# A change to a kernel

A Trainium2 kernel in Tile for eight cores. Each change is traced through the code before it is run; then its result is given, and at the end why.

## The inputs

From the reference program:

~~~python
kernel_name = 'mk_prb_d1_jaxref_r4_d80e76'
~~~

The reference program's inputs, by name, type and shape, before any split over the cores:

~~~text
L0_attn_x: bfloat16 [8, 1024, 256]
L0_attn_Wq: bfloat16 [256, 512]
L0_attn_Wk: bfloat16 [256, 512]
L0_attn_Wv: bfloat16 [256, 256]
L0_attn_Wo: bfloat16 [256, 256]
L0_attn_lambda_q1: bfloat16 [16]
L0_attn_lambda_k1: bfloat16 [16]
L0_attn_lambda_q2: bfloat16 [16]
L0_attn_lambda_k2: bfloat16 [16]
L0_attn_gamma: bfloat16 [256]
L0_attn_beta: bfloat16 [256]
L0_ffn_q_node_w: bfloat16 [15, 256]
L0_ffn_q_node_b: bfloat16 [15]
L0_ffn_q_w1: bfloat16 [16, 256, 64]
L0_ffn_q_b1: bfloat16 [16, 64]
L0_ffn_q_w2: bfloat16 [16, 64, 256]
L0_ffn_q_b2: bfloat16 [16, 256]
L0_ffn_k_node_w: bfloat16 [15, 256]
L0_ffn_k_node_b: bfloat16 [15]
L0_ffn_k_w1: bfloat16 [16, 256, 64]
L0_ffn_k_b1: bfloat16 [16, 64]
L0_ffn_k_w2: bfloat16 [16, 64, 256]
L0_ffn_k_b2: bfloat16 [16, 256]
L0_ffn_v_node_w: bfloat16 [15, 256]
L0_ffn_v_node_b: bfloat16 [15]
L0_ffn_v_w1: bfloat16 [16, 256, 64]
L0_ffn_v_b1: bfloat16 [16, 64]
L0_ffn_v_w2: bfloat16 [16, 64, 256]
L0_ffn_v_b2: bfloat16 [16, 256]
~~~

## The kernel

This version passes the check below. Parts that the changes do not touch are left out, as marked.

~~~python
import math
from itertools import chain
import concourse.bass as bass
from concourse import mybir
from concourse.masks import make_identity
_SH = (("core_a", "core_b", "hbm"), None, None)
def input_shard_spec():
    return {"L0_attn_x": _SH}
BF = mybir.dt.bfloat16
F32 = mybir.dt.float32
OP = mybir.AluOpType
AF = mybir.ActivationFunctionType
AX = mybir.AxisListType
P = 128
BIG = float(2.0**100)
LAMBDA_INIT = 0.8 - 0.6 * math.exp(-0.3 * 11)
ATTN_SCALE = 0.25
SAFE = 68.0
CYCLE_PE_NS = 1500.0
def kernel(tc, ins, outs):
    nc = tc.nc
    from contextlib import ExitStack
    with ExitStack() as ctx:
        _body(ctx, tc, nc, ins, outs[0])
def _body(ctx, tc, nc, ins, out):
    V, S, G, T = nc.vector, nc.scalar, nc.gpsimd, nc.tensor
    const = ctx.enter_context(tc.sbuf_pool(name="const", bufs=1))
    hp = ctx.enter_context(tc.sbuf_pool(name="hid", bufs=1))
    wk = ctx.enter_context(tc.sbuf_pool(name="work", bufs=2))
    pp = ctx.enter_context(tc.sbuf_pool(name="probs", bufs=10))
    psS = ctx.enter_context(tc.psum_pool(name="psS", bufs=3))
    psF = ctx.enter_context(tc.psum_pool(name="psF", bufs=2))
    def A(k):
        t = ins["L0_" + k]
        return t[tuple(slice(None) for _ in t.shape)]
    xr = const.tile([P, 8, 256], BF, name="xr")
    xv = A("attn_x")[0].rearrange("(p t) d -> p t d", t=8)
    wq = hp.tile([P, 2, 512], BF, name="wq", offset=40960)
    wkk = hp.tile([P, 2, 512], BF, name="wkk", offset=43008)
# ... lines 40 to 43 left out
    ident = const.tile([P, P], BF, name="ident")
    make_identity(nc, ident[:])
    wv = const.tile([P, 2, 256], BF, name="wv")
    wo = const.tile([P, 2, 256], BF, name="wo")
    nc.sync.dma_start(out=wv[:], in_=A("attn_Wv").rearrange("(ko p) m -> p ko m", p=P))
    nodes = const.tile([45, 256], BF, name="nodes")
    nbB = const.tile([P, 45], BF, name="nbB")
    lamv = const.tile([P, 4, 16], BF, name="lamv")
    for f, p in enumerate("kvq"):
        nc.sync.dma_start(out=nodes[15 * f : 15 * f + 15, :], in_=A(f"ffn_{p}_node_w"))
        nc.sync.dma_start(out=nbB[:, 15 * f : 15 * f + 15], in_=A(f"ffn_{p}_node_b").partition_broadcast(P))
    for n, k in enumerate(("lambda_q1", "lambda_k1", "lambda_q2", "lambda_k2")):
        nc.sync.dma_start(out=lamv[:, n, :], in_=A("attn_" + k).partition_broadcast(P))
    w1, w2, b2x, lx = {}, {}, {}, {}
    for f, p in enumerate("kvq"):
        w1[f] = const.tile([P, 2, 16, 64], BF, name=f"w1{p}")
        b2x[f] = const.tile([96, 256], BF, name=f"b2x{p}")
        lx[f] = const.tile([96, 1024], BF, name=f"lx{p}")
        G.memset(b2x[f][:], 0.0)
        G.memset(lx[f][:], 0.0)
        for ko in range(2):
            nc.sync.dma_start(
                out=w1[f][:, ko, :, :],
                in_=A(f"ffn_{p}_w1")[:, ko * P : (ko + 1) * P, :].rearrange("l p h -> p l h"),
            )
        if f == 1:
            w2[f] = const.tile([P, 8, 256], BF, name=f"w2{p}")
            nc.sync.dma_start(
                out=w2[f][:], in_=A(f"ffn_{p}_w2").rearrange("l h d -> (l h) d").rearrange("(m p) d -> p m d", p=P)
            )
        for r in range(2):
            nc.sync.dma_start(out=b2x[f][32 * f + 16 * r : 32 * f + 16 * r + 16, :], in_=A(f"ffn_{p}_b2"))
    gam = const.tile([P, 256], BF, name="gam")
    bet = const.tile([P, 256], BF, name="bet")
    nc.sync.dma_start(out=wo[:], in_=A("attn_Wo").rearrange("(ko p) m -> p ko m", p=P))
    nc.sync.dma_start(out=gam[:], in_=A("attn_gamma").partition_broadcast(P))
    nc.sync.dma_start(out=bet[:], in_=A("attn_beta").partition_broadcast(P))
    ones = const.tile([P, P], BF, name="ones")
    G.memset(ones[:], 1.0)
    I32 = mybir.dt.int32
    evn = const.tile([P, 2], F32, name="evn")
    id4 = ident[:].rearrange("p (j c) -> p j c", c=32)
    for s in range(2):
        V.tensor_reduce(out=evn[:, s : s + 1], in_=id4[:, :, 16 * s : 16 * s + 16], axis=AX.XY, op=OP.add)
    def rsqrt(out_, var, n, tag):
        v = wk.tile([P, n], F32, name=f"rv{tag}")
        w = wk.tile([P, n], F32, name=f"rw{tag}")
        V.tensor_scalar(out=v[:], in0=var, scalar1=1e-5, scalar2=None, op0=OP.add)
        V.tensor_scalar(out=out_.bitcast(I32), in0=v[:].bitcast(I32), scalar1=1, scalar2=None, op0=OP.logical_shift_right)
        V.tensor_scalar(out=out_.bitcast(I32), in0=out_.bitcast(I32), scalar1=-1.0, scalar2=1597463007.0, op0=OP.mult, op1=OP.add)
        for _ in range(3):
            V.scalar_tensor_tensor(out=w[:], in0=out_, scalar=-0.5, in1=out_, op0=OP.mult, op1=OP.mult)
            V.tensor_tensor(out=w[:], in0=w[:], in1=v[:], op=OP.mult)
            V.scalar_tensor_tensor(out=out_, in0=w[:], scalar=1.5, in1=out_, op0=OP.add, op1=OP.mult)
        return v
    def rsqrt1(out_, var):
        v = wk.tile([P, 1], F32, name="rv1")
        hv_ = wk.tile([P, 1], F32, name="rh1")
        w = wk.tile([P, 1], F32, name="rw1")
        V.tensor_scalar(out=v[:], in0=var, scalar1=1e-5, scalar2=None, op0=OP.add)
        V.tensor_scalar(out=hv_[:], in0=var, scalar1=1e-5, scalar2=-0.5, op0=OP.add, op1=OP.mult)
        V.tensor_scalar(out=out_.bitcast(I32), in0=v[:].bitcast(I32), scalar1=1, scalar2=None, op0=OP.logical_shift_right)
        V.tensor_scalar(out=out_.bitcast(I32), in0=out_.bitcast(I32), scalar1=-1.0, scalar2=1597463007.0, op0=OP.mult, op1=OP.add)
        for _ in range(3):
            V.scalar_tensor_tensor(out=w[:], in0=out_, scalar=hv_[:], in1=out_, op0=OP.mult, op1=OP.mult)
            V.scalar_tensor_tensor(out=out_, in0=w[:], scalar=1.5, in1=out_, op0=OP.add, op1=OP.mult)
    st = const.tile([P, 8, 6], F32, name="st")
    mv = const.tile([P, 8, 2], F32, name="mv")
    rstd = const.tile([P, 8], F32, name="rstd")
    std = const.tile([P, 8], F32, name="std")
    nmr = const.tile([P, 8], F32, name="nmr")
    xn = hp.tile([P, 8, 256], BF, name="xn", offset=32768)
    xT = const.tile([P, 2, 1024], BF, name="xT")
    xnT = const.tile([P, 2, 1024], BF, name="xnT")
    def ln_half(h):
        t4 = slice(4 * h, 4 * h + 4)
        for t in range(4 * h, 4 * h + 4):
            V.bn_stats(out=st[:, t, :], in_=xr[:, t, :])
        for t in range(4 * h, 4 * h + 4):
            V.bn_aggr(out=mv[:, t, :], in_=st[:, t, :])
        v = rsqrt(rstd[:, t4], mv[:, t4, 1], 4, "a")
        V.scalar_tensor_tensor(out=nmr[:, t4], in0=mv[:, t4, 0], scalar=-1.0, in1=rstd[:, t4], op0=OP.mult, op1=OP.mult)
        for t in range(4 * h, 4 * h + 4):
            if t % 2 == 0 and h == 0:
                S.activation(out=xn[:, t, :], in_=xr[:, t, :], func=AF.Identity, scale=rstd[:, t : t + 1], bias=nmr[:, t : t + 1])
            else:
                V.tensor_scalar(
                    out=xn[:, t, :], in0=xr[:, t, :], scalar1=mv[:, t, 0:1], scalar2=rstd[:, t : t + 1],
                    op0=OP.subtract, op1=OP.mult,
                )
        V.tensor_tensor(out=std[:, t4], in0=v[:], in1=rstd[:, t4], op=OP.mult)
    def tr_half(src, dst, h):
        ps = psF.tile([P, 2, 512], BF, name="F")
        for t in range(4):
            for ko in range(2):
                T.transpose(ps[:, ko, t * P : (t + 1) * P], src[:, 4 * h + t, ko * P : (ko + 1) * P], ident[:])
        V.tensor_copy(out=dst[:, :, h * 512 : (h + 1) * 512], in_=ps[:])
    QT = [const.tile([P, 4, 1024], BF, name=f"QT{s}") for s in range(2)]
    KT = const.tile([P, 4, 1024], BF, name="KT")
    Vx = const.tile([P, 8, 16, 17], BF, name="Vx")
    qm = const.tile([P, 4, 2], F32, name="qm")
    km = const.tile([P, 4], F32, name="km")
    def proj_mm(w, i, h):
        ps = psF.tile([P, 512], F32, name="F")
        for ko in range(2):
            T.matmul(ps[:], w[:, ko, i * P : (i + 1) * P], xnT[:, ko, h * 512 : (h + 1) * 512], start=ko == 0, stop=ko == 1)
        return ps
    def proj_k(i, h, eng=None):
        ps = proj_mm(wkk, i, h)
        dst = KT[:, i, h * 512 : (h + 1) * 512]
        if eng is S:
            S.activation(out=dst, in_=ps[:], func=AF.Copy)
        else:
            V.tensor_copy(out=dst, in_=ps[:])
    def proj_q0(h):
        ps = proj_mm(wq, 0, h)
        sl = slice(h * 512, (h + 1) * 512)
        V.tensor_scalar(out=QT[0][:, 0, sl], in0=ps[:], scalar1=evn[:, 0:1], scalar2=None, op0=OP.mult)
        if h == 0:
            S.activation(out=QT[1][:, 0, sl], in_=ps[:], func=AF.Copy, scale=evn[:, 1:2])
        else:
            V.tensor_scalar(out=QT[1][:, 0, sl], in0=ps[:], scalar1=evn[:, 1:2], scalar2=None, op0=OP.mult)
    def proj_q(i, h):
        ps = proj_mm(wq, i, h)
        sl = slice(h * 512, (h + 1) * 512)
        qu = wk.tile([P, 512], BF, name="qu")
        V.tensor_copy(out=qu[:], in_=ps[:])
        for s in range(2):
            G.tensor_scalar(out=QT[s][:, i, sl], in0=qu[:], scalar1=evn[:, s : s + 1], scalar2=1.0, op0=OP.mult, op1=OP.mult)
        V.tensor_reduce(out=qm[:, i, h : h + 1], in_=qu[:], axis=AX.X, op=OP.max, apply_absolute_value=True)
    def proj_bg(i, h):
        proj_k(i, h)
        yield 540
        proj_q(i, h)
        yield 540
    bad = const.tile([P, 1], F32, name="bad")
    badi = const.tile([P, 1], I32, name="badi")
    attn_fb = const.tile([P, 8, 256], BF, name="attn_fb")
    G.memset(attn_fb[:], 0.0)
    grp = const.tile([P, 8], F32, name="grp")
    def score_bound():
        V.tensor_reduce(out=grp[:], in_=ident[:].rearrange("p (g c) -> p g c", c=16), axis=AX.X, op=OP.add)
        for s in range(2):
            V.tensor_reduce(out=qm[:, 0, s : s + 1], in_=QT[s][:, 0, :], axis=AX.X, op=OP.max, apply_absolute_value=True)
            yield 50
        for i in range(4):
            V.tensor_reduce(out=km[:, i : i + 1], in_=KT[:, i, :], axis=AX.X, op=OP.max, apply_absolute_value=True)
            yield 50
        qx = wk.tile([P, 4], F32, name="qx", bufs=1)
        V.tensor_tensor(out=qx[:], in0=qm[:, :, 0], in1=qm[:, :, 1], op=OP.max)
        V.tensor_tensor(out=qx[:], in0=qx[:], in1=km[:], op=OP.mult)
        px = wk.tile([P, 4, 8], BF, name="px", bufs=1)
        V.tensor_tensor(
            out=px[:], in0=qx[:].unsqueeze(2).to_broadcast([P, 4, 8]), in1=grp[:].unsqueeze(1).to_broadcast([P, 4, 8]), op=OP.mult
        )
        yield 200
        ps = psF.tile([P, 512], F32, name="F")
        T.matmul(ps[:, 0:32], ones[:], px[:].rearrange("p a b -> p (a b)"), start=True, stop=True)
        V.tensor_reduce(out=bad[:], in_=ps[:, 0:32], axis=AX.X, op=OP.max)
        V.tensor_scalar(out=bad[:], in0=bad[:], scalar1=SAFE / ATTN_SCALE, scalar2=None, op0=OP.is_gt)
        V.tensor_copy(out=badi[:], in_=bad[:])
        yield 50
    def fallback():
        flag = nc.values_load(badi[0:1, 0:1], min_val=0, max_val=1)
        with tc.If(flag > 0):
            with tc.For_i(0, 8, hint_engines=()) as t, tc.For_i(0, 4, hint_engines=()) as i, tc.For_i(0, 4, hint_engines=()) as j:
                for s in range(2):
                    qh = wk.tile([P, P], BF, name="qh")
                    V.tensor_tensor(
                        out=qh[:], in0=QT[s][:, bass.ds(i, 1), bass.ds(t * P, P)].rearrange("p a b -> p (a b)"),
                        in1=grp[:, bass.ds(j * 2 + s, 1)].to_broadcast([P, P]), op=OP.mult,
                    )
                    m2 = wk.tile([P, 2], F32, name="fm2")
                    s2 = wk.tile([P, 2], F32, name="fs2")
                    nm = wk.tile([P, 1], F32, name="nm")
                    pf = wk.tile([P, 1024], BF, name="pf")
                    ssum = wk.tile([P, 1], F32, name="ssum")
                    for done in range(2):
                        for h in range(2):
                            sl = slice(h * 512, (h + 1) * 512)
                            ps = psF.tile([P, 512], F32, name="F")
                            T.matmul(ps[:], qh[:], KT[:, bass.ds(i, 1), sl].rearrange("p a b -> p (a b)"), start=True, stop=True)
                            if not done:
                                V.tensor_reduce(out=m2[:, h : h + 1], in_=ps[:], axis=AX.X, op=OP.max)
                            else:
                                S.activation(out=pf[:, sl], in_=ps[:], func=AF.Exp, bias=nm[:], scale=ATTN_SCALE, accum_out=s2[:, h : h + 1])
                        if not done:
                            V.tensor_tensor(out=nm[:], in0=m2[:, 0:1], in1=m2[:, 1:2], op=OP.max)
                            V.tensor_scalar(out=nm[:], in0=nm[:], scalar1=-ATTN_SCALE, scalar2=None, op0=OP.mult)
                    V.tensor_tensor(out=ssum[:], in0=s2[:, 0:1], in1=s2[:, 1:2], op=OP.add)
                    V.reciprocal(out=ssum[:], in_=ssum[:])
                    if s == 1:
                        V.tensor_tensor(out=ssum[:], in0=ssum[:], in1=lam[:], op=OP.mult)
                    pt = psF.tile([P, 8, P], BF, name="F")
                    for kt in range(8):
                        T.transpose(pt[:, kt, :], pf[:, kt * P : (kt + 1) * P], ident[:])
                    ptS = wk.tile([P, 8, P], BF, name="ptS")
                    V.tensor_copy(out=ptS[:], in_=pt[:])
                    po = psF.tile([P, 512], F32, name="F")
                    for kt in range(8):
                        T.matmul(
                            po[:, 0:16], ptS[:, kt, :], Vx[:, kt, bass.ds(i * 4 + j, 1), 0:16].rearrange("p a b -> p (a b)"),
                            start=kt == 0, stop=kt == 7,
                        )
                    of = wk.tile([P, 16], F32, name=f"of{s}")
                    V.tensor_scalar(out=of[:], in0=po[:, 0:16], scalar1=ssum[:], scalar2=None, op0=OP.mult)
                    if s == 0:
                        of0 = of
                V.tensor_tensor(
                    out=attn_fb[:, bass.ds(t, 1), bass.ds(i * 64 + j * 16, 16)],
                    in0=of0[:].unsqueeze(1), in1=of[:].unsqueeze(1), op=OP.subtract,
                )
    def guard(t0, n, c0, c1):
        V.copy_predicated(
            out=attn[:, t0 : t0 + n, c0:c1], mask=badi[:].unsqueeze(2).to_broadcast([P, n, c1 - c0]), data=attn_fb[:, t0 : t0 + n, c0:c1]
        )
    lam = const.tile([P, 1], F32, name="lam")
    ones3 = const.tile([P, 3, 96], BF, name="ones3")
    G.memset(ones3[:], 0.0)
    for f in range(3):
        G.memset(ones3[:, f, 32 * f : 32 * f + 32], 1.0)
    RB = const.tile([96, P], BF, name="RB")
    def small_consts():
        id3 = ident[0:96, 0:96].rearrange("p (f c) -> p f c", c=32)
        rbm = wk.tile([96, 1], F32, name="rbm", bufs=1)
        V.tensor_reduce(out=rbm[:], in_=id3[:, 0, 21:24], axis=AX.X, op=OP.add)
        V.tensor_scalar(out=RB[:], in0=ones[0:96, :], scalar1=rbm[:], scalar2=None, op0=OP.mult)
        lp = wk.tile([P, 2, 16], F32, name="lp", bufs=1)
        ls = wk.tile([P, 2], F32, name="ls", bufs=1)
        le = wk.tile([P, 2], F32, name="le", bufs=1)
        lv = lamv[:].rearrange("p (a b) d -> p a b d", b=2)
        V.tensor_tensor(out=lp[:], in0=lv[:, :, 0, :], in1=lv[:, :, 1, :], op=OP.mult)
        V.tensor_reduce(out=ls[:], in_=lp[:], axis=AX.X, op=OP.add)
        S.activation(out=le[:], in_=ls[:], func=AF.Exp)
        V.tensor_tensor(out=lam[:], in0=le[:, 0:1], in1=le[:, 1:2], op=OP.subtract)
        V.tensor_scalar(out=lam[:], in0=lam[:], scalar1=LAMBDA_INIT, scalar2=None, op0=OP.add)
    def proj_v(kt2):
        ps = psF.tile([P, 2, 256], F32, name="F")
        for a in range(2):
            kt = 2 * kt2 + a
            for ko in range(2):
                T.matmul(ps[:, a, :], xnT[:, ko, kt * P : (kt + 1) * P], wv[:, ko, :], start=(a == 0 and ko == 0), stop=ko == 1, skip_group_check=True)
        V.tensor_copy(
            out=Vx[:, 2 * kt2 : 2 * kt2 + 2, :, 0:16], in_=ps[:].rearrange("p a (h d) -> p a h d", d=16)
        )
        yield 550
    nwT = const.tile([P, 2, 45], BF, name="nwT")
    cN = const.tile([P, 45], F32, name="cN")
    E = hp.tile([P, 24, 32], BF, name="E", offset=16384)
    E2 = hp.tile([P, 24, 32], BF, name="E2", offset=18432)
    ET = const.tile([96, 1024], BF, name="ET")
    E2T = const.tile([96, 1024], BF, name="E2T")
    rb = const.tile([P, 1024], F32, name="rb")
    negm = const.tile([P, 8], F32, name="negm")
    pc = const.tile([P, 7, 8], BF, name="pc")
    tf = const.tile([P, 8], F32, name="tf")
    def pieces(src, dst_idx):
        cur = src
        for n, d in enumerate(dst_idx):
            V.tensor_copy(out=pc[:, d, :], in_=cur)
            if n + 1 < len(dst_idx):
                V.tensor_tensor(out=tf[:], in0=cur, in1=pc[:, d, :], op=OP.subtract)
                cur = tf[:]
    def prep_ffn():
        G.memset(E[:], 0.0)
        V.tensor_scalar(out=negm[:], in0=mv[:, :, 0], scalar1=-1.0, scalar2=None, op0=OP.mult)
        ps = psF.tile([P, 2, 512], BF, name="F")
        for ko in range(2):
            T.transpose(ps[:, ko, 0:45], nodes[:, ko * P : (ko + 1) * P], ident[0:45, 0:45])
        V.tensor_copy(out=nwT[:], in_=ps[:, :, 0:45])
        yield 300
        ps = psF.tile([P, 512], F32, name="F")
        for t in range(8):
            for ko in range(2):
                T.matmul(ps[:, t * 45 : (t + 1) * 45], xT[:, ko, t * P : (t + 1) * P], nwT[:, ko, :], start=(t == 0 and ko == 0), stop=ko == 1, skip_group_check=True)
        for ko in range(2):
            T.matmul(ps[:, 400:445], ones[:], nwT[:, ko, :], start=False, stop=ko == 1, skip_group_check=True)
        V.tensor_copy(out=cN[:], in_=ps[:, 400:445])
        s1 = hp.tile([P, 8, 45], F32, name="s1", offset=0)
        s2 = hp.tile([P, 8, 45], F32, name="s2", offset=2048)
        b8 = lambda a: a.unsqueeze(1).to_broadcast([P, 8, 45])
        b45 = lambda a: a.unsqueeze(2).to_broadcast([P, 8, 45])
        V.tensor_tensor(out=s1[:], in0=b8(nbB[:]), in1=b45(std[:]), op=OP.mult)
        V.tensor_tensor(out=s2[:], in0=b8(cN[:]), in1=b45(negm[:]), op=OP.mult)
        V.tensor_tensor(out=s1[:], in0=s1[:], in1=s2[:], op=OP.add)
        V.tensor_tensor(out=s2[:], in0=ps[:, 0:360].rearrange("p (t n) -> p t n", n=45), in1=s1[:], op=OP.add)
        bits = hp.tile([P, 24, 15], F32, name="bits", offset=4096)
        V.tensor_scalar(
            out=bits[:], in0=s2[:].rearrange("p t (f n) -> p (t f) n", n=15), scalar1=0.0, scalar2=None, op0=OP.is_ge
        )
        prev = None
        for lv_ in range(4):
            n = 1 << lv_
            cur = hp.tile([P, 24, n, 2], F32, name=f"pl{lv_}", offset=6144 + 2048 * lv_)
            bl = bits[:, :, n - 1 : 2 * n - 1]
            if prev is None:
                V.tensor_copy(out=cur[:, :, :, 1], in_=bl)
                V.tensor_scalar(out=cur[:, :, :, 0], in0=bl, scalar1=-1.0, scalar2=1.0, op0=OP.mult, op1=OP.add)
            else:
                pv = prev[:].rearrange("p g a b -> p g (a b)")
                V.tensor_tensor(out=cur[:, :, :, 1], in0=pv, in1=bl, op=OP.mult)
# ... lines 345 to 347 left out
        pieces(std[:], [0, 1])
        pieces(negm[:], [2, 3])
        pieces(rstd[:], [4, 5, 6])
        V.tensor_scalar(out=E[:, :, 0:16], in0=sel, scalar1=-1.0, scalar2=None, op0=OP.add)
        E4 = E[:].rearrange("p (t f) c -> p t f c", f=3)
        for col, d in ((16, 0), (17, 1), (18, 2), (19, 2), (20, 3), (21, 4), (22, 5), (23, 6)):
            V.tensor_copy(out=E4[:, :, :, col], in_=pc[:, d, :].unsqueeze(2).to_broadcast([P, 8, 3]))
        sel4 = sel.rearrange("p (t f) l -> p t (f l)", f=3)
# ... lines 356 to 365 left out
        for src, dst in ((E, ET), (E2, E2T)):
            ps = psF.tile([P, 1024], BF, name="F")
# ... lines 368 to 371 left out
        for h in range(2):
            ps = psF.tile([P, 512], F32, name="F")
# ... lines 374 to 376 left out
    chs = hp.tile([96, 1024], BF, name="chs", offset=36864)
    cls_ = hp.tile([96, 1024], BF, name="cls", offset=38912)
    def prep_lx():
# ... lines 380 to 390 left out
        for h in range(2):
            ps = psF.tile([P, 512], F32, name="F")
# ... lines 393 to 406 left out
    FR = mybir.dt.float32r
    hid, hv = [], []
    def alloc_hidden(f):
        if f == 1:
            hv.extend(hp.tile([P, 1024], BF, name=f"hv{m}", offset=2048 * m) for m in range(8))
        else:
            hid[:] = [hp.tile([P, 1024], FR, name=f"hid{f}{m}", offset=4096 * m) for m in range(8)]
    w2f = {}
    def w2_wide(f):
        w2f[f] = const.tile([P, 8, 256], FR, name="w2f")
        G.dma_start(
            out=w2f[f][:], in_=A("ffn_%s_w2" % "kvq"[f]).rearrange("l h d -> (l h) d").rearrange("(m p) d -> p m d", p=P)
        )
    def ffn_hidden(f):
        alloc_hidden(f)
        for m in range(8):
            if f == 2 and m == 3:
                yield "fallback"
            for h in range(2):
                sl = slice(h * 512, (h + 1) * 512)
                ps = psF.tile([P, 512], F32, name="F")
# ... lines 428 to 436 left out
    qk_hi = {f: [const.tile([P, 1024], BF, name=f"qk{f}h{d}") for d in range(2)] for f in (0, 2)}
    qk_lo = {f: [const.tile([P, 1024], BF, name=f"qk{f}l{d}") for d in range(2)] for f in (0, 2)}
    def ffn_out_t(f):
        for d in range(2):
            for h in range(2):
                sl = slice(h * 512, (h + 1) * 512)
                ps = psF.tile([P, 512], F32, name="F")
                T.matmul(ps[:], b2x[f][:, d * P : (d + 1) * P], E2T[:, sl], start=True, stop=False)
                for m in range(8):
                    T.matmul(ps[:], w2f[f][:, m, d * P : (d + 1) * P], hid[m][:, sl], start=False, stop=m == 7)
                    if m == 3:
                        yield 1150
                qf = wk.tile([P, 512], F32, name="hf", bufs=2)
                if f == 0:
                    V.scalar_tensor_tensor(out=qf[:], in0=ps[:], scalar=1.0 / 16.0, in1=rb[:, sl], op0=OP.mult, op1=OP.mult)
                else:
                    V.tensor_copy(out=qf[:], in_=ps[:])
                G.tensor_copy(out=qk_hi[f][d][:, sl], in_=qf[:])
                G.tensor_tensor(out=qk_lo[f][d][:, sl], in0=qf[:], in1=qk_hi[f][d][:, sl], op=OP.subtract)
                yield 1150
    vvb = []
    def ffn_out_v(f):
        vvb.append(hp.tile([P, 8, 256], BF, name="vv", offset=40960))
        vv = vvb[0]
        for kt in range(8):
            ps = psF.tile([P, 512], F32, name="F")
            ts_ = slice(kt * P, (kt + 1) * P)
            T.matmul(ps[:, 0:256], E2T[:, ts_], b2x[f][:], start=True, stop=False)
            for m in range(8):
                T.matmul(ps[:, 0:256], hv[m][:, ts_], w2[f][:, m, :], start=False, stop=m == 7)
            V.tensor_scalar(out=vv[:, kt, :], in0=ps[:, 0:256], scalar1=rstd[:, kt : kt + 1], scalar2=None, op0=OP.mult)
            yield 1200
    xb = const.tile([P, 8, 256], F32, name="xb")
    fa = {}
    def fa_scores(t, h):
        ts_ = slice(t * P, (t + 1) * P)
        sl = slice(h * 512, (h + 1) * 512)
        if h == 0:
            fa[t] = {"sc": hp.tile([P, 1024], F32, name=f"sc{t}", offset=16384 + 4096 * (t % 2)), "mx": wk.tile([P, 2], F32, name="mx")}
        ps = psF.tile([P, 512], F32, name="F")
        n = 0
        for a, b in ((qk_hi, qk_hi), (qk_hi, qk_lo), (qk_lo, qk_hi)):
            for d in range(2):
                T.matmul(ps[:], a[2][d][:, ts_], b[0][d][:, sl], start=n == 0, stop=n == 5)
                n += 1
        V.tensor_scalar(
            out=fa[t]["sc"][:, sl], in0=ps[:], scalar1=1.0, scalar2=None, op0=OP.mult, op1=OP.max, accum_out=fa[t]["mx"][:, h : h + 1]
        )
        if h == 1:
            nm = wk.tile([P, 1], F32, name="nm")
            V.tensor_tensor(out=nm[:], in0=fa[t]["mx"][:, 0:1], in1=fa[t]["mx"][:, 1:2], op=OP.max)
            V.scalar_tensor_tensor(out=nm[:], in0=nm[:], scalar=-1.0, in1=rstd[:, t : t + 1], op0=OP.mult, op1=OP.mult)
            pf = fa[t]["pf"] = wk.tile([P, 1024], BF, name="pf")
            ssum = fa[t]["ssum"] = wk.tile([P, 1], F32, name="fsum", bufs=4)
            S.activation(out=pf[:], in_=fa[t]["sc"][:], func=AF.Exp, bias=nm[:], scale=rstd[:, t : t + 1], accum_out=ssum[:])
        return 1600
    def fa_pt(t):
        pt = psF.tile([P, 8, P], BF, name="F")
        for kt in range(8):
            T.transpose(pt[:, kt, :], fa[t]["pf"][:, kt * P : (kt + 1) * P], ident[:])
        fa[t]["ptS"] = wk.tile([P, 8, P], BF, name="ptS")
        V.tensor_copy(out=fa[t]["ptS"][:], in_=pt[:])
        V.reciprocal(out=fa[t]["ssum"][:], in_=fa[t]["ssum"][:])
        return 550
    def fa_pv(t):
        po = psF.tile([P, 512], F32, name="F")
        for kt in range(8):
            T.matmul(po[:, 0:256], fa[t]["ptS"][:, kt, :], vvb[0][:, kt, :], start=kt == 0, stop=kt == 7)
        V.scalar_tensor_tensor(out=xb[:, t, :], in0=po[:, 0:256], scalar=fa[t]["ssum"][:], in1=xb[:, t, :], op0=OP.mult, op1=OP.add)
        ffn_done[0] = t + 1
        return 1080
    attn = hp.tile([P, 8, 256], BF, name="attn", offset=32768)
    keep = {}
    def qk(u, k0):
        q0, w, i, s = u
        g = 512 // w
        tiles = []
        pss = [psS.tile([P, 2, 512], F32, name="S") for _ in range(2)]
        for a in range(g):
            kt = k0 + a
            for j in range(4):
                r = slice(32 * j, 32 * j + 32)
                T.matmul(
                    pss[j // 2][:, j % 2, a * w : (a + 1) * w], KT[r, i, kt * P : (kt + 1) * P], QT[s][r, i, q0 : q0 + w],
                    start=True, stop=True,
                )
        for jp in range(2):
            pt = pp.tile([P, 2, 512], BF, name="P")
            S.activation(out=pt[:], in_=pss[jp][:], func=AF.Exp, scale=ATTN_SCALE)
            tiles.append(pt)
        return tiles
    def av_piece(u, k0, tiles, first, last):
        q0, w, i, s = u
        nq = w // P
        g = 512 // w
        if first:
            keep["ps"] = psF.tile([P, nq, 4, 17], F32, name="F")
        ps = keep["ps"]
        for a in range(g):
            for j in range(4):
                for qt in range(nq):
                    T.matmul(
                        ps[:, qt, j, :], tiles[j // 2][:, j % 2, a * w + qt * P : a * w + (qt + 1) * P], Vx[:, k0 + a, 4 * i + j, :],
                        start=first and a == 0 and j == 0 and qt == 0, stop=last and a == g - 1, skip_group_check=True,
                    )
        if not last:
            return
        ktend = k0 + g
        src = ps[:]
        if w == 512:
            if ktend == 4:
                keep["part"] = wk.tile([P, 4, 4, 17], F32, name="part")
                V.tensor_copy(out=keep["part"][:], in_=ps[:])
                return
            tot = wk.tile([P, 4, 4, 17], F32, name="tot", bufs=1)
            V.tensor_tensor(out=tot[:], in0=ps[:], in1=keep["part"][:], op=OP.add)
            src = tot[:]
        r = wk.tile([P, nq, 4], F32, name="rcp")
        V.reciprocal(out=r[:], in_=src[:, :, :, 16])
        if s == 1:
            V.tensor_scalar(out=r[:], in0=r[:], scalar1=lam[:], scalar2=None, op0=OP.mult)
        o = wk.tile([P, nq, 4, 16], F32, name=f"o{s}")
        V.tensor_tensor(out=o[:], in0=src[:, :, :, 0:16], in1=r[:].unsqueeze(3).to_broadcast([P, nq, 4, 16]), op=OP.mult)
        if s == 0:
            keep["o0"] = o
        else:
            t0 = q0 // P
            V.tensor_tensor(
                out=attn[:, t0 : t0 + nq, 64 * i : 64 * i + 64].rearrange("p t (h d) -> p t h d", d=16),
                in0=keep["o0"][:], in1=o[:], op=OP.subtract,
            )
            if q0 > 0:
                guard(t0, nq, 64 * i, 64 * i + 64)
    yt = {}
    def final(q0, w):
        t0, n = q0 // P, w // P
        y = yt[q0] = hp.tile([P, n, 256], BF, name=f"y{q0}", offset=36864 + 2 * 256 * t0)
        if q0 == 0:
            guard(0, n, 0, 256)
        aT = wk.tile([P, 2, n, P], BF, name="aT", bufs=1)
        ps = psF.tile([P, 2, n, P], BF, name="F")
# ... lines 578 to 580 left out
        V.tensor_copy(out=aT[:], in_=ps[:])
        yield 140 * n
        for qp in range(0, n, 2):
            m = min(2, n - qp)
            ps = psF.tile([P, 2, 256], F32, name="F")
            for a in range(m):
                for ko in range(2):
                    T.matmul(ps[:, a, :], aT[:, ko, qp + a, :], wo[:, ko, :], start=(a == 0 and ko == 0), stop=ko == 1, skip_group_check=True)
            s2 = wk.tile([P, 2, 6], F32, name="st2")
            m2 = wk.tile([P, 2, 2], F32, name="mv2")
            yn = wk.tile([P, 2, 256], F32, name="yn", bufs=1)
            for a in range(m):
                V.bn_stats(out=s2[:, a, :], in_=ps[:, a, :])
                V.bn_aggr(out=m2[:, a, :], in_=s2[:, a, :])
            for a in range(m):
                V.scalar_tensor_tensor(
                    out=yn[:, a, :], in0=ps[:, a, :], scalar=m2[:, a, 0:1], in1=gam[:], op0=OP.subtract, op1=OP.mult
                )
            yield 900 * m
            l2 = wk.tile([P, 2], F32, name="l2")
            if m == 1:
                rsqrt1(l2[:, 0:1], m2[:, 0, 1:2])
            else:
                rsqrt(l2[:], m2[:, :, 1], 2, "b")
            for a in range(m):
                V.scalar_tensor_tensor(
                    out=y[:, qp + a, :], in0=yn[:, a, :], scalar=l2[:, a : a + 1], in1=xb[:, t0 + qp + a, :], op0=OP.mult, op1=OP.add
                )
            yield 300 * m
    def send(q0, w):
        t0, n = q0 // P, w // P
        ev = hp.tile([P, 8, n * 256], BF, name=f"ev{q0}", offset=2048 * (t0 * 2 if t0 == 0 else {4: 0, 6: 4, 7: 6}[t0]))
        with tc.collective(replica_groups=[list(range(8))], shared_outs=[ev[:]], sems=1) as cc:
            (recv,) = cc.sems
            cc.remote_dma_broadcast_einops(
                ev[:], yt[q0][:].rearrange("p t d -> p (t d)"), remote_sem=recv, repeat="R p f -> S p R f"
            )
            cc.wait_inc(recv, 16, acquire=[ev[:]])
        ov = out[:, :, :].rearrange("r (p t) d -> p r t d", t=8)[:, :, t0 : t0 + n, :]
        last = t0 + n == 8
        for r in range(0, 8, 4):
            for t in range(n):
                eng = nc.scalar if last and r else nc.sync
                eng.dma_start(
                    out=ov[:, r : r + 4, t, :], in_=ev[:, r : r + 4, t * 256 : (t + 1) * 256]
                )
    def run(g):
        for _ in g:
            pass
    with tc.manual_schedule(engines={mybir.EngineType.PE}):
        ln_half(0)
        tr_half(xn, xnT, 0)
        proj_q0(0)
        proj_k(0, 0, S)
        ln_half(1)
        G.memset(Vx[:], 1.0)
        chunks = [(0, 512), (512, 256), (768, 128), (896, 128)]
        ffn_done = [0]
        def background():
            tr_half(xn, xnT, 1)
            yield 700
            yield from proj_v(0)
            proj_k(0, 1)
            yield 540
            for k in range(1, 4):
                yield from proj_v(k)
            small_consts()
            yield from proj_bg(1, 0)
            proj_k(1, 1)
            yield 540
            for h in range(2):
                tr_half(xr, xT, h)
                yield 700
            for t in range(8):
                G.tensor_tensor(out=xb[:, t, :], in0=xr[:, t, :], in1=bet[:], op=OP.add)
            yield from prep_ffn()
            yield from prep_lx()
            yield from proj_bg(2, 0)
            proj_k(2, 1)
            yield 540
            w2_wide(0)
            yield from ffn_hidden(0)
            yield from proj_bg(3, 0)
            proj_k(3, 1)
            yield 540
            proj_q0(1)
            yield 540
            for i in range(1, 4):
                proj_q(i, 1)
                yield 540
            yield from ffn_out_t(0)
            yield from score_bound()
            yield from ffn_hidden(2)
            yield from ffn_out_t(2)
            yield from ffn_hidden(1)
            yield from ffn_out_v(1)
            for t in range(10):
                if t < 8:
                    yield fa_scores(t, 0)
                if t >= 2:
                    yield fa_pv(t - 2)
                if t < 8:
                    yield fa_scores(t, 1)
                if 1 <= t <= 8:
                    yield fa_pt(t - 1)
                if t == 6:
                    yield from finish(chunks[0])
        def finish(ch):
            yield from final(*ch)
            send(*ch)
        work = []
        for q0, w in chunks:
            for i in range(4):
                for s in range(2):
                    for k0 in range(0, 8, 512 // w):
                        work.append(((q0, w, i, s), k0))
        bg = background()
        credit = 0.0
        spent = [0.0]
        pieces_q = []
        group = []
        after = []
        want = []
        def take(budget):
            used = 0.0
            while used < budget:
                d = next(bg, None)
                if d is None:
                    return used
                if d == "fallback":
                    want.append(d)
                    continue
                used += d
                spent[0] += d
            return used
        for c, (u, k0) in enumerate(work):
            q0, w, i, s = u
            tiles = qk(u, k0)
            if want and not pieces_q:
                want.clear()
                fallback()
                w2_wide(2)
            credit += CYCLE_PE_NS
            if pieces_q:
                credit -= take(min(credit, 500)) if credit > 0 else 0
                for _ in range(2):
                    if pieces_q:
                        av_piece(*pieces_q.pop(0))
                        credit -= 420
            credit -= take(credit) if credit > 0 else 0
            group.append((u, k0, tiles))
            g = 512 // w
            if k0 + g == 8 or (w == 512 and k0 == 3):
                for n, (uu, kk, tt) in enumerate(group):
                    pieces_q.append((uu, kk, tt, n == 0, n == len(group) - 1))
                group = []
            if i == 3 and s == 1 and k0 + g == 8 and q0 > 0:
                after.append((q0, w))
            elif after and not pieces_q and after[0][0] + after[0][1] <= ffn_done[0] * P and not (c % 2):
                bg = chain(finish(after.pop(0)), bg)
        print("bg total", spent[0], sum(1 for _ in bg))
        while pieces_q:
            av_piece(*pieces_q.pop(0))
        for ch in after:
            run(finish(ch))
~~~

## The check

Each version is built for the chip and then run in the instruction-level simulator with its race detector on. The run must end, and the outputs must be finite and agree with the reference within bounds. A version can fail by a data race, a semaphore race, a deadlock, NaN or inf, wrong values, a read of memory that it has not written, or a refusal by the build. The simulator fills memory that was never written with NaN and refuses most reads of bytes that still belong to an earlier tile. Tile gives a tile its slot at its first write; tiles of one tag take their slots in the order in which the code first writes them, while other ready work may be reordered; a deadlock over slots is found when the kernel is built.

## Change 1, to the kernel above

~~~diff
--- before.py
+++ after.py
@@ -16,7 +16,7 @@
 LAMBDA_INIT = 0.8 - 0.6 * math.exp(-0.3 * 11)
 ATTN_SCALE = 0.25
 SAFE = 68.0
-CYCLE_PE_NS = 1500.0
+CYCLE_PE_NS = 1480.0
 def kernel(tc, ins, outs):
     nc = tc.nc
     from contextlib import ExitStack
@@ -59,8 +59,6 @@
         w1[f] = const.tile([P, 2, 16, 64], BF, name=f"w1{p}")
         b2x[f] = const.tile([96, 256], BF, name=f"b2x{p}")
         lx[f] = const.tile([96, 1024], BF, name=f"lx{p}")
-        G.memset(b2x[f][:], 0.0)
-        G.memset(lx[f][:], 0.0)
         for ko in range(2):
             nc.sync.dma_start(
                 out=w1[f][:, ko, :, :],
@@ -71,8 +69,6 @@
             nc.sync.dma_start(
                 out=w2[f][:], in_=A(f"ffn_{p}_w2").rearrange("l h d -> (l h) d").rearrange("(m p) d -> p m d", p=P)
             )
-        for r in range(2):
-            nc.sync.dma_start(out=b2x[f][32 * f + 16 * r : 32 * f + 16 * r + 16, :], in_=A(f"ffn_{p}_b2"))
     gam = const.tile([P, 256], BF, name="gam")
     bet = const.tile([P, 256], BF, name="bet")
     nc.sync.dma_start(out=wo[:], in_=A("attn_Wo").rearrange("(ko p) m -> p ko m", p=P))
@@ -80,6 +76,8 @@
     nc.sync.dma_start(out=bet[:], in_=A("attn_beta").partition_broadcast(P))
     ones = const.tile([P, P], BF, name="ones")
     G.memset(ones[:], 1.0)
+    mhalf = const.tile([P, 8], F32, name="mhalf")
+    G.memset(mhalf[:], -0.5)
     I32 = mybir.dt.int32
     evn = const.tile([P, 2], F32, name="evn")
     id4 = ident[:].rearrange("p (j c) -> p j c", c=32)
@@ -87,26 +85,9 @@
         V.tensor_reduce(out=evn[:, s : s + 1], in_=id4[:, :, 16 * s : 16 * s + 16], axis=AX.XY, op=OP.add)
     def rsqrt(out_, var, n, tag):
         v = wk.tile([P, n], F32, name=f"rv{tag}")
-        w = wk.tile([P, n], F32, name=f"rw{tag}")
         V.tensor_scalar(out=v[:], in0=var, scalar1=1e-5, scalar2=None, op0=OP.add)
-        V.tensor_scalar(out=out_.bitcast(I32), in0=v[:].bitcast(I32), scalar1=1, scalar2=None, op0=OP.logical_shift_right)
-        V.tensor_scalar(out=out_.bitcast(I32), in0=out_.bitcast(I32), scalar1=-1.0, scalar2=1597463007.0, op0=OP.mult, op1=OP.add)
-        for _ in range(3):
-            V.scalar_tensor_tensor(out=w[:], in0=out_, scalar=-0.5, in1=out_, op0=OP.mult, op1=OP.mult)
-            V.tensor_tensor(out=w[:], in0=w[:], in1=v[:], op=OP.mult)
-            V.scalar_tensor_tensor(out=out_, in0=w[:], scalar=1.5, in1=out_, op0=OP.add, op1=OP.mult)
+        G.tensor_tensor(out=out_, in0=v[:], in1=mhalf[:, 0:n], op=OP.pow)
         return v
-    def rsqrt1(out_, var):
-        v = wk.tile([P, 1], F32, name="rv1")
-        hv_ = wk.tile([P, 1], F32, name="rh1")
-        w = wk.tile([P, 1], F32, name="rw1")
-        V.tensor_scalar(out=v[:], in0=var, scalar1=1e-5, scalar2=None, op0=OP.add)
-        V.tensor_scalar(out=hv_[:], in0=var, scalar1=1e-5, scalar2=-0.5, op0=OP.add, op1=OP.mult)
-        V.tensor_scalar(out=out_.bitcast(I32), in0=v[:].bitcast(I32), scalar1=1, scalar2=None, op0=OP.logical_shift_right)
-        V.tensor_scalar(out=out_.bitcast(I32), in0=out_.bitcast(I32), scalar1=-1.0, scalar2=1597463007.0, op0=OP.mult, op1=OP.add)
-        for _ in range(3):
-            V.scalar_tensor_tensor(out=w[:], in0=out_, scalar=hv_[:], in1=out_, op0=OP.mult, op1=OP.mult)
-            V.scalar_tensor_tensor(out=out_, in0=w[:], scalar=1.5, in1=out_, op0=OP.add, op1=OP.mult)
     st = const.tile([P, 8, 6], F32, name="st")
     mv = const.tile([P, 8, 2], F32, name="mv")
     rstd = const.tile([P, 8], F32, name="rstd")
@@ -115,14 +96,18 @@
     xn = hp.tile([P, 8, 256], BF, name="xn", offset=32768)
     xT = const.tile([P, 2, 1024], BF, name="xT")
     xnT = const.tile([P, 2, 1024], BF, name="xnT")
-    def ln_half(h):
-        t4 = slice(4 * h, 4 * h + 4)
-        for t in range(4 * h, 4 * h + 4):
+    epsv = {}
+    def ln_stats(h, ts_):
+        for t in ts_:
             V.bn_stats(out=st[:, t, :], in_=xr[:, t, :])
         for t in range(4 * h, 4 * h + 4):
             V.bn_aggr(out=mv[:, t, :], in_=st[:, t, :])
-        v = rsqrt(rstd[:, t4], mv[:, t4, 1], 4, "a")
-        V.scalar_tensor_tensor(out=nmr[:, t4], in0=mv[:, t4, 0], scalar=-1.0, in1=rstd[:, t4], op0=OP.mult, op1=OP.mult)
+        t4 = slice(4 * h, 4 * h + 4)
+        epsv[h] = rsqrt(rstd[:, t4], mv[:, t4, 1], 4, "a")
+    def ln_apply(h):
+        t4 = slice(4 * h, 4 * h + 4)
+        if h == 0:
+            V.scalar_tensor_tensor(out=nmr[:, t4], in0=mv[:, t4, 0], scalar=-1.0, in1=rstd[:, t4], op0=OP.mult, op1=OP.mult)
         for t in range(4 * h, 4 * h + 4):
             if t % 2 == 0 and h == 0:
                 S.activation(out=xn[:, t, :], in_=xr[:, t, :], func=AF.Identity, scale=rstd[:, t : t + 1], bias=nmr[:, t : t + 1])
@@ -131,7 +116,9 @@
                     out=xn[:, t, :], in0=xr[:, t, :], scalar1=mv[:, t, 0:1], scalar2=rstd[:, t : t + 1],
                     op0=OP.subtract, op1=OP.mult,
                 )
-        V.tensor_tensor(out=std[:, t4], in0=v[:], in1=rstd[:, t4], op=OP.mult)
+    def ln_std(h):
+        t4 = slice(4 * h, 4 * h + 4)
+        V.tensor_tensor(out=std[:, t4], in0=epsv[h][:], in1=rstd[:, t4], op=OP.mult)
     def tr_half(src, dst, h):
         ps = psF.tile([P, 2, 512], BF, name="F")
         for t in range(4):
@@ -159,10 +146,7 @@
         ps = proj_mm(wq, 0, h)
         sl = slice(h * 512, (h + 1) * 512)
         V.tensor_scalar(out=QT[0][:, 0, sl], in0=ps[:], scalar1=evn[:, 0:1], scalar2=None, op0=OP.mult)
-        if h == 0:
-            S.activation(out=QT[1][:, 0, sl], in_=ps[:], func=AF.Copy, scale=evn[:, 1:2])
-        else:
-            V.tensor_scalar(out=QT[1][:, 0, sl], in0=ps[:], scalar1=evn[:, 1:2], scalar2=None, op0=OP.mult)
+        V.tensor_scalar(out=QT[1][:, 0, sl], in0=ps[:], scalar1=evn[:, 1:2], scalar2=None, op0=OP.mult)
     def proj_q(i, h):
         ps = proj_mm(wq, i, h)
         sl = slice(h * 512, (h + 1) * 512)
@@ -179,7 +163,6 @@
     bad = const.tile([P, 1], F32, name="bad")
     badi = const.tile([P, 1], I32, name="badi")
     attn_fb = const.tile([P, 8, 256], BF, name="attn_fb")
-    G.memset(attn_fb[:], 0.0)
     grp = const.tile([P, 8], F32, name="grp")
     def score_bound():
         V.tensor_reduce(out=grp[:], in_=ident[:].rearrange("p (g c) -> p g c", c=16), axis=AX.X, op=OP.add)
@@ -259,9 +242,6 @@
         )
     lam = const.tile([P, 1], F32, name="lam")
     ones3 = const.tile([P, 3, 96], BF, name="ones3")
-    G.memset(ones3[:], 0.0)
-    for f in range(3):
-        G.memset(ones3[:, f, 32 * f : 32 * f + 32], 1.0)
     RB = const.tile([96, P], BF, name="RB")
     def small_consts():
         id3 = ident[0:96, 0:96].rearrange("p (f c) -> p f c", c=32)
@@ -305,7 +285,6 @@
                 V.tensor_tensor(out=tf[:], in0=cur, in1=pc[:, d, :], op=OP.subtract)
                 cur = tf[:]
     def prep_ffn():
-        G.memset(E[:], 0.0)
         V.tensor_scalar(out=negm[:], in0=mv[:, :, 0], scalar1=-1.0, scalar2=None, op0=OP.mult)
         ps = psF.tile([P, 2, 512], BF, name="F")
         for ko in range(2):
@@ -319,6 +298,9 @@
         for ko in range(2):
             T.matmul(ps[:, 400:445], ones[:], nwT[:, ko, :], start=False, stop=ko == 1, skip_group_check=True)
         V.tensor_copy(out=cN[:], in_=ps[:, 400:445])
+        raw = hp.tile([P, 8, 45], F32, name="raw", offset=20480)
+        V.tensor_copy(out=raw[:], in_=ps[:, 0:360].rearrange("p (t n) -> p t n", n=45))
+        yield 900
         s1 = hp.tile([P, 8, 45], F32, name="s1", offset=0)
         s2 = hp.tile([P, 8, 45], F32, name="s2", offset=2048)
         b8 = lambda a: a.unsqueeze(1).to_broadcast([P, 8, 45])
@@ -326,13 +308,16 @@
         V.tensor_tensor(out=s1[:], in0=b8(nbB[:]), in1=b45(std[:]), op=OP.mult)
         V.tensor_tensor(out=s2[:], in0=b8(cN[:]), in1=b45(negm[:]), op=OP.mult)
         V.tensor_tensor(out=s1[:], in0=s1[:], in1=s2[:], op=OP.add)
-        V.tensor_tensor(out=s2[:], in0=ps[:, 0:360].rearrange("p (t n) -> p t n", n=45), in1=s1[:], op=OP.add)
+        V.tensor_tensor(out=s2[:], in0=raw[:], in1=s1[:], op=OP.add)
         bits = hp.tile([P, 24, 15], F32, name="bits", offset=4096)
         V.tensor_scalar(
             out=bits[:], in0=s2[:].rearrange("p t (f n) -> p (t f) n", n=15), scalar1=0.0, scalar2=None, op0=OP.is_ge
         )
+        yield 700
         prev = None
         for lv_ in range(4):
+            if lv_ == 3:
+                yield 700
             n = 1 << lv_
             cur = hp.tile([P, 24, n, 2], F32, name=f"pl{lv_}", offset=6144 + 2048 * lv_)
             bl = bits[:, :, n - 1 : 2 * n - 1]
@@ -345,6 +330,7 @@
                 V.tensor_tensor(out=cur[:, :, :, 0], in0=pv, in1=cur[:, :, :, 1], op=OP.subtract)
             prev = cur
         sel = prev[:].rearrange("p g a b -> p g (a b)")
+        yield 700
         pieces(std[:], [0, 1])
         pieces(negm[:], [2, 3])
         pieces(rstd[:], [4, 5, 6])
@@ -352,6 +338,7 @@
         E4 = E[:].rearrange("p (t f) c -> p t f c", f=3)
         for col, d in ((16, 0), (17, 1), (18, 2), (19, 2), (20, 3), (21, 4), (22, 5), (23, 6)):
             V.tensor_copy(out=E4[:, :, :, col], in_=pc[:, d, :].unsqueeze(2).to_broadcast([P, 8, 3]))
+        yield 700
         sel4 = sel.rearrange("p (t f) l -> p t (f l)", f=3)
         E24 = E2[:].rearrange("p (t f) c -> p t f c", f=3)
         for r in range(2):
@@ -444,8 +431,8 @@
                 T.matmul(ps[:], b2x[f][:, d * P : (d + 1) * P], E2T[:, sl], start=True, stop=False)
                 for m in range(8):
                     T.matmul(ps[:], w2f[f][:, m, d * P : (d + 1) * P], hid[m][:, sl], start=False, stop=m == 7)
-                    if m == 3:
-                        yield 1150
+                    if m in (1, 4):
+                        yield 800
                 qf = wk.tile([P, 512], F32, name="hf", bufs=2)
                 if f == 0:
                     V.scalar_tensor_tensor(out=qf[:], in0=ps[:], scalar=1.0 / 16.0, in1=rb[:, sl], op0=OP.mult, op1=OP.mult)
@@ -453,7 +440,7 @@
                     V.tensor_copy(out=qf[:], in_=ps[:])
                 G.tensor_copy(out=qk_hi[f][d][:, sl], in_=qf[:])
                 G.tensor_tensor(out=qk_lo[f][d][:, sl], in0=qf[:], in1=qk_hi[f][d][:, sl], op=OP.subtract)
-                yield 1150
+                yield 800
     vvb = []
     def ffn_out_v(f):
         vvb.append(hp.tile([P, 8, 256], BF, name="vv", offset=40960))
@@ -479,6 +466,8 @@
             for d in range(2):
                 T.matmul(ps[:], a[2][d][:, ts_], b[0][d][:, sl], start=n == 0, stop=n == 5)
                 n += 1
+                if n == 3:
+                    yield 800
         V.tensor_scalar(
             out=fa[t]["sc"][:, sl], in0=ps[:], scalar1=1.0, scalar2=None, op0=OP.mult, op1=OP.max, accum_out=fa[t]["mx"][:, h : h + 1]
         )
@@ -489,7 +478,7 @@
             pf = fa[t]["pf"] = wk.tile([P, 1024], BF, name="pf")
             ssum = fa[t]["ssum"] = wk.tile([P, 1], F32, name="fsum", bufs=4)
             S.activation(out=pf[:], in_=fa[t]["sc"][:], func=AF.Exp, bias=nm[:], scale=rstd[:, t : t + 1], accum_out=ssum[:])
-        return 1600
+        yield 800
     def fa_pt(t):
         pt = psF.tile([P, 8, P], BF, name="F")
         for kt in range(8):
@@ -592,16 +581,13 @@
             for a in range(m):
                 V.bn_stats(out=s2[:, a, :], in_=ps[:, a, :])
                 V.bn_aggr(out=m2[:, a, :], in_=s2[:, a, :])
+            l2 = wk.tile([P, 2], F32, name="l2")
+            rsqrt(l2[:, 0:m], m2[:, 0:m, 1], m, f"b{m}")
             for a in range(m):
                 V.scalar_tensor_tensor(
                     out=yn[:, a, :], in0=ps[:, a, :], scalar=m2[:, a, 0:1], in1=gam[:], op0=OP.subtract, op1=OP.mult
                 )
-            yield 900 * m
-            l2 = wk.tile([P, 2], F32, name="l2")
-            if m == 1:
-                rsqrt1(l2[:, 0:1], m2[:, 0, 1:2])
-            else:
-                rsqrt(l2[:], m2[:, :, 1], 2, "b")
+            yield 600 * m
             for a in range(m):
                 V.scalar_tensor_tensor(
                     out=y[:, qp + a, :], in0=yn[:, a, :], scalar=l2[:, a : a + 1], in1=xb[:, t0 + qp + a, :], op0=OP.mult, op1=OP.add
@@ -627,16 +613,32 @@
     def run(g):
         for _ in g:
             pass
-    with tc.manual_schedule(engines={mybir.EngineType.PE}):
-        ln_half(0)
+    def pool_init():
+        G.memset(Vx[:, :, :, 16:17], 1.0)
+        G.memset(E[:], 0.0)
+        G.memset(ones3[:], 0.0)
+        for f in range(3):
+            G.memset(ones3[:, f, 32 * f : 32 * f + 32], 1.0)
+        for f, p in enumerate("kvq"):
+            G.memset(lx[f][:], 0.0)
+            G.memset(b2x[f][:], 0.0)
+            for r in range(2):
+                nc.sync.dma_start(out=b2x[f][32 * f + 16 * r : 32 * f + 16 * r + 16, :], in_=A(f"ffn_{p}_b2"))
+        G.memset(attn_fb[:], 0.0)
+    with tc.manual_schedule(engines={mybir.EngineType.PE, mybir.EngineType.DVE, mybir.EngineType.Pool}):
+        ln_stats(0, [0, 1, 2, 3])
+        V.bn_stats(out=st[:, 4, :], in_=xr[:, 4, :])
+        V.bn_stats(out=st[:, 5, :], in_=xr[:, 5, :])
+        ln_apply(0)
         tr_half(xn, xnT, 0)
+        proj_k(0, 0, S)
         proj_q0(0)
-        proj_k(0, 0, S)
-        ln_half(1)
-        G.memset(Vx[:], 1.0)
+        pool_init()
         chunks = [(0, 512), (512, 256), (768, 128), (896, 128)]
         ffn_done = [0]
         def background():
+            ln_stats(1, [6, 7])
+            ln_apply(1)
             tr_half(xn, xnT, 1)
             yield 700
             yield from proj_v(0)
@@ -645,6 +647,8 @@
             for k in range(1, 4):
                 yield from proj_v(k)
             small_consts()
+            for h in range(2):
+                ln_std(h)
             yield from proj_bg(1, 0)
             proj_k(1, 1)
             yield 540
@@ -676,15 +680,13 @@
             yield from ffn_out_v(1)
             for t in range(10):
                 if t < 8:
-                    yield fa_scores(t, 0)
+                    yield from fa_scores(t, 0)
                 if t >= 2:
                     yield fa_pv(t - 2)
                 if t < 8:
-                    yield fa_scores(t, 1)
+                    yield from fa_scores(t, 1)
                 if 1 <= t <= 8:
                     yield fa_pt(t - 1)
-                if t == 6:
-                    yield from finish(chunks[0])
         def finish(ch):
             yield from final(*ch)
             send(*ch)
@@ -697,10 +699,9 @@
         bg = background()
         credit = 0.0
         spent = [0.0]
-        pieces_q = []
+        bursts = []
         group = []
         after = []
-        want = []
         def take(budget):
             used = 0.0
             while used < budget:
@@ -708,7 +709,8 @@
                 if d is None:
                     return used
                 if d == "fallback":
-                    want.append(d)
+                    fallback()
+                    w2_wide(2)
                     continue
                 used += d
                 spent[0] += d
@@ -716,30 +718,29 @@
         for c, (u, k0) in enumerate(work):
             q0, w, i, s = u
             tiles = qk(u, k0)
-            if want and not pieces_q:
-                want.clear()
-                fallback()
-                w2_wide(2)
             credit += CYCLE_PE_NS
-            if pieces_q:
-                credit -= take(min(credit, 500)) if credit > 0 else 0
-                for _ in range(2):
-                    if pieces_q:
-                        av_piece(*pieces_q.pop(0))
-                        credit -= 420
-            credit -= take(credit) if credit > 0 else 0
+            burst = bursts[0] if bursts and bursts[0][0] <= c else None
+            if burst:
+                bursts.pop(0)
+                for n, (uu, kk, tt) in enumerate(burst[1]):
+                    av_piece(uu, kk, tt, n == 0, n == len(burst[1]) - 1)
+                    credit -= 420
+                uu, kk, _ = burst[1][-1]
+                if uu[2] == 3 and uu[3] == 1 and kk + 512 // uu[1] == 8:
+                    after.append((uu[0], uu[1]))
+            if credit > 0 and not (burst and len(burst[1]) > 2):
+                if after and after[0][0] + after[0][1] <= ffn_done[0] * P:
+                    bg = chain(finish(after.pop(0)), bg)
+                credit -= take(credit)
             group.append((u, k0, tiles))
             g = 512 // w
             if k0 + g == 8 or (w == 512 and k0 == 3):
-                for n, (uu, kk, tt) in enumerate(group):
-                    pieces_q.append((uu, kk, tt, n == 0, n == len(group) - 1))
+                bursts.append((c + 2, group))
                 group = []
-            if i == 3 and s == 1 and k0 + g == 8 and q0 > 0:
-                after.append((q0, w))
-            elif after and not pieces_q and after[0][0] + after[0][1] <= ffn_done[0] * P and not (c % 2):
-                bg = chain(finish(after.pop(0)), bg)
-        print("bg total", spent[0], sum(1 for _ in bg))
-        while pieces_q:
-            av_piece(*pieces_q.pop(0))
+        print("bg total", spent[0], "left", sum(d for d in bg))
+        for _, group in bursts:
+            for n, (uu, kk, tt) in enumerate(group):
+                av_piece(uu, kk, tt, n == 0, n == len(group) - 1)
+        after.append(chunks[-1])
         for ch in after:
             run(finish(ch))
~~~

### Trace

**Step 1. The hunks, in order.**
- `CYCLE_PE_NS` goes from 1500 to 1480: pacing credit only.
- Memsets of `b2x`, `lx`, `attn_fb`, `ones3`, `E` and the `b2x` DMAs move into `pool_init`. `Vx` is memset only at column 16.
- New `mhalf` [P,8] F32. `rsqrt` becomes one GpSimd `pow`; `rsqrt1` goes.
- `ln_half` splits into `ln_stats`, `ln_apply`, `ln_std`; `epsv` holds the `rva` tiles.
- `proj_q0` writes both halves on VectorE.
- `prep_ffn` gets `raw` at hid offset 20480 and more yields.
- `ffn_out_t` and `fa_scores` yield inside accumulation groups.
- `final` computes `l2` before its yield.
- `manual_schedule` now includes DVE and Pool.
- AV pieces run as whole bursts at `c + 2`. `fallback` is called from `take`. Chunk 0's finish goes through `after`.

**Step 2. Who writes `mv`, `rstd`, `std`?** `ln_stats(0,[0,1,2,3])` writes stats 0..3, aggregates 0..3 and calls `rsqrt`. Two loose `bn_stats` write 4 and 5. `ln_stats(1,[6,7])` adds 6 and 7, then aggregates 4..7. All eight are covered. `nmr` is filled for columns 0..3 only, and its one printed reader has `h == 0`. `ln_std` reads `epsv[0]` and `epsv[1]`: tag `rva`, two tiles, work `bufs=2`, later tags are `rvb1` and `rvb2`. `ln_std` is issued before `prep_ffn` reads `std`. Closed.

**Step 3. Is the `pow` legal?** `G.tensor_tensor(out=out_, in0=v[:], in1=mhalf[:, 0:n], op=OP.pow)`: all three operands are F32 in SBUF, so GpSimd's lack of PSUM access is not touched. Shapes: [P,4] three times, then [P,m] with m 1 or 2 in `final`. `mhalf` is written at the top. (var+1e-5)^-0.5 is the right function. The Trainium skill does not say whether this engine offers `pow`; this stays a residual risk, with no printed line against it.

**Step 4. Moved memsets.** `Vx` columns 0..15 come from `proj_v`, column 16 from `pool_init`. Is each V block issued before its first AV? At c=0 the credit is 1480; `take` runs 700 + 550 + 540 = 1790, so `tr_half`, `proj_v(0)` and `proj_k(0,1)` are out. At c=1 the credit is 1170; 550 three times gives `proj_v(1..3)`. The first burst is at c=5. K columns 512.. are first used at c=4. Both in time. `b2x` is memset before its DMAs, in one function, and read far later. `E` occupies 16384..17920; `raw` 20480..21920; `E2` 18432..19968; `pl3` ends at 13824; `xn` starts at 32768. None meets `E` during its longer life. The left-out parts of `prep_ffn` and `prep_lx` are not judged.

**Step 5. Can the P tiles deadlock?** Pool `probs` has 10 slots and each `qk` takes two. The 512 wide groups hold four cycles; group 0..3 closes at c=3 and its burst is due at c=5, after `qk` of c=5. Tiles written in code order by then: 6 × 2 = 12, over 10. So the exps of tiles 11 and 12 wait for AV piece 0, which comes later in code. Is there a cycle? PE order: the `qk(5)` matmuls need score slots freed by the exps of tiles 8 and 9, which have P slots. `psS` has three slots, so S10, S11, S12 fit. Then PE reaches AV piece 0, which reads tiles 1 and 2 only; its end frees two P slots and exps 11 and 12 go. Nothing on PE or DVE between depends on 11 or 12, because the burst follows `qk` directly and `take` runs after it, and not at all for bursts longer than 2. ScalarE is outside the manual list, and nothing the burst needs lies behind exp 11. In the middle, c=9: tiles of c=4..9, 12 again, same pattern. In the 128 wide chunks groups hold two cycles, so at most four cycles of those chunks are held. No cycle.

**Step 6. `psF` with two slots.** A burst opens `keep["ps"]` and finishes with it before returning, so nothing of AV stays open across `take`. A background group may stay open: `ffn_out_t` after m 1 and 4, `fa_scores` after n == 3. One slot is then held; AV, or a finish placed in front, uses the other. Does `final` yield with a bank open? `ps` is copied to `aT` before `yield 140 * n`, and the second `ps` is last read for `yn` before `yield 600 * m`. So at most two are open. Passing code already let a long-open tile stand beside many short ones through free slots. `prep_ffn` copies `raw` and `cN` before `yield 900`, so its bank is done too.

**Step 7. Two finishes nested?** `yn` and `aT` have `bufs=1`. With DVE in code order, a second finish prepended in the middle of the first would write `yn` before the first has read its own: a deadlock. Can it occur? The condition is `after[0][0] + after[0][1] <= ffn_done[0] * P`, needing 4, 6, 7. Once finish(0) is prepended at `ffn_done` = 4, the background stands still until it ends, so `ffn_done` stays 4 and chunk 512 is not admitted. Nesting needs `ffn_done` to be ahead when a chunk enters `after`. One tile of FFN attention costs 3200 + 1080 + 550, about 4.8 µs, more than any single `take`. Credit over all 128 cycles is about 189 − 54 = 135 µs; the background before `fa_scores` is estimated at 78 to 95 µs, so 4 is reached near c=98 to 115. Chunks 0 and 512 are then queued or about to be, and 768 enters near c=113. By that estimate they run one at a time. It depends on the unseen yields of `ffn_hidden`, so it is not certain, but the margin is several cycles.

**Step 8. `fallback` and `guard`.** The marker comes at m == 3 of `ffn_hidden(2)`, before that m's `ps`. No AV bank is open. `w2_wide(2)` reuses the `w2f` slot after `ffn_out_t(0)`, all issued. The first guarded write is near c=73, with about 80 µs of credit; the marker is estimated near 53 µs. `badi` and `attn_fb` are written first. The closing `sum(d for d in bg)` would fail on a string, but the marker has long been consumed by then.

**Step 9. Tail.** Work length is 64 + 32 + 16 + 16 = 128. At c=127 the group of 124..125 is popped; 126..127 remains and runs after the loop, then `after.append(chunks[-1])`. Chunk 768 was appended in the loop. Every chunk is finished once. `ev0` at 0..16384 overlays `hv`, last read in `ffn_out_v`, earlier than any `fa_pv`.

**Step 10. Other code orders.** With PE, DVE and Pool in code order, each wait points backwards in code except the exps of step 5. Projections for i=1, 2, 3 are due at c=16, 32, 48; credit at 48 is about 53 µs against some 35 µs needed. `fa_scores` keeps its writes in the same order; `pf`, `ptS`, `mx` stay within two live tiles.

**Step 11. Weighing.** No certain fault was found. The riskiest new access is the P tile write beyond ten slots, closed by `bursts.append((c + 2, group))` together with the burst that follows `qk` directly. Next come nested finishes (a deadlock) and the legality of `pow`. A pass is forecast, with a deadlock as the likeliest alternative.

Verdict before the run: it passes the check (chance of passing: 75 in 100).

### Result

The version passed the check.

## Why change 1 passed

A near version read memory that it had not written, or went out of bounds:

~~~text
concourse.bass_interp.WorkerFailure: Worker process crashed during simulation: 1 (exit code 1), 2 (exit code 1), 3 (exit code 1), 4 (exit code 1), 5 (exit code 1), 6 (exit code 1), 7 (exit code 1), 8 (exit code 1)
Worker 1 raised RuntimeError: Attempt to read data for sbuf tensor mv_170 (id: 31) accessed memory that's partially uninitialized
(The other workers' errors are in this exception's `raised`, and on stderr.)
~~~

From that version to this one:

~~~diff
--- before.py
+++ after.py
@@ -101,9 +101,8 @@
         for t in ts_:
             V.bn_stats(out=st[:, t, :], in_=xr[:, t, :])
-        for t in ts_:
+        for t in range(4 * h, 4 * h + 4):
             V.bn_aggr(out=mv[:, t, :], in_=st[:, t, :])
-        if ts_[-1] % 4 == 3:
-            t4 = slice(4 * h, 4 * h + 4)
-            epsv[h] = rsqrt(rstd[:, t4], mv[:, t4, 1], 4, "a")
+        t4 = slice(4 * h, 4 * h + 4)
+        epsv[h] = rsqrt(rstd[:, t4], mv[:, t4, 1], 4, "a")
     def ln_apply(h):
         t4 = slice(4 * h, 4 * h + 4)
@@ -639,9 +638,5 @@
         ffn_done = [0]
         def background():
-            for t in (6, 7):
-                V.bn_stats(out=st[:, t, :], in_=xr[:, t, :])
-            ln_stats(1, [7])
-            for t in (4, 5, 6):
-                V.bn_aggr(out=mv[:, t, :], in_=st[:, t, :])
+            ln_stats(1, [6, 7])
             ln_apply(1)
             tr_half(xn, xnT, 1)
~~~

Normalisation of the second half is where it most easily breaks. `rsqrt(rstd[:, t4], mv[:, t4, 1], 4, "a")` reads four columns of `mv` at once, so all four must be aggregated before it in code order. Here `ln_stats(1, [6, 7])` runs `bn_stats` for 6 and 7 (4 and 5 were written by the two loose calls), then `for t in range(4 * h, 4 * h + 4)` runs `bn_aggr` for 4, 5, 6 and 7, and only then reaches `rsqrt`.

The near version called `ln_stats(1, [7])` with `for t in ts_` around `bn_aggr`. Of columns 4 to 7 only `mv[:, 7, :]` was aggregated by then, `ts_[-1] % 4 == 3` held, and `rsqrt` read columns 4 to 7. The loop over `(4, 5, 6)` stood after the call, too late. The message names `mv_170` as partially uninitialized. It does not print the reading instruction; likely it is the `V.tensor_scalar` with `in0=var`, the first reader of that slice.

The deciding rule comes from the task's check and the message: most reads, this one of `mv` among them, need their bytes written earlier, and a later writer cannot supply them. Tile's ordering follows accesses as the code lists them.

The other risk, twelve `P` tiles over ten slots, does not become a deadlock: the burst's AV pieces follow `qk` directly, ahead of any `take` of that cycle, and the first piece reads only tiles that already hold slots.

The trace in hindsight. The forecast was right. Step 2 decided it: stats 4 and 5 from the loose calls, 6 and 7 from `ln_stats`, then aggregation of 4..7 before `rsqrt`. The near version breaks exactly that.

Recounted: 1790 and 1170 of credit, 12 `P` tiles at c=5, `raw` ending at 21920, 128 work items, 4830 per FFN tile.

Steps 7, 8 and 10 rest partly on unseen yields of `ffn_hidden` and `prep_lx` ("78 to 95 µs", "near 53 µs", "some 35 µs"); step 6 also cannot see the bodies left out. Step 5 names the 512 and 128 wide chunks but passes over 256, where groups again hold four cycles.

The pass settles, for this build and simulator, `pow` on GpSimd and the feared slot deadlocks; not run on a chip.

To carry over. When a statistics routine is split so that aggregation is spread over several calls, check that every column a batched read takes is written earlier in code order, not merely somewhere nearby.
